# A change to a kernel

A Trainium2 kernel in Tile for eight cores. Each change is traced through the code before it is run; then its result is given, and at the end why.

## The reference

~~~python
import numpy as np
import jax
import jax.numpy as jnp
def _softmax(x, axis=-1):
    return jax.nn.softmax(x, axis=axis)
def _gelu(x):
    return jax.nn.gelu(x, approximate=True)
def _silu(x):
    return jax.nn.silu(x)
def _sigmoid(x):
    return jax.nn.sigmoid(x)
def _layernorm(x, axis=-1, eps=1e-05):
    m = jnp.mean(x, axis=axis, keepdims=True)
    v = jnp.var(x, axis=axis, keepdims=True)
    return (x - m) / jnp.sqrt(v + eps)
def _scatter_add(tgt, idx, src, axis=0):
    return tgt.at[idx].add(src)
def _segment_sum(src, seg, n):
    return jax.ops.segment_sum(src, seg, n)
kernel_name = 'mk_macaron_d1_jaxref_r4_28c420'
def setup_float32(seed: int=0):
    np.random.seed(seed)
    _w = jnp.asarray
    def _L0_attn_setup():
        import jax, jax.numpy as jnp
        import numpy as np
        EMB = 256
        HEADS = 16
        HEADSIZE = EMB // HEADS
        EPS = 1e-05
        def _layernorm(x, g, b):
            m = jnp.mean(x, axis=-1, keepdims=True)
            v = jnp.mean((x - m) ** 2, axis=-1, keepdims=True)
            return (x - m) * jax.lax.rsqrt(v + EPS) * g + b
        key = jax.random.key(0)
        ks = jax.random.split(key, 6)
        B, T = (4, 512)
        s = 1.0 / np.sqrt(EMB)
        return {'x': jax.random.normal(ks[0], (B, T, EMB), dtype=jnp.float32), 'Wk': jax.random.normal(ks[1], (EMB, EMB), dtype=jnp.float32) * s, 'Wq': jax.random.normal(ks[2], (EMB, EMB), dtype=jnp.float32) * s, 'Wv': jax.random.normal(ks[3], (EMB, EMB), dtype=jnp.float32) * s, 'Wo': jax.random.normal(ks[4], (EMB, EMB), dtype=jnp.float32) * s, 'bo': jnp.zeros((EMB,), dtype=jnp.float32), 'kln_g': jnp.ones((HEADSIZE,), dtype=jnp.float32), 'kln_b': jnp.zeros((HEADSIZE,), dtype=jnp.float32), 'qln_g': jnp.ones((HEADSIZE,), dtype=jnp.float32), 'qln_b': jnp.zeros((HEADSIZE,), dtype=jnp.float32)}
    _L0_attn_in = _L0_attn_setup()
    def _L0_ffn_setup():
        import jax, jax.numpy as jnp
        import numpy as np
        B, S, D = (8, 1024, 256)
        E, R, K = (6, 16, 2)
        key = jax.random.key(0)
        ks = jax.random.split(key, 9)
        sc = 0.02
        return {'x': jax.random.normal(ks[0], (B, S, D), jnp.float32), 'base_W': jax.random.normal(ks[1], (D, D), jnp.float32) * sc, 'base_b': jax.random.normal(ks[2], (D,), jnp.float32) * sc, 'shared_A': jax.random.normal(ks[3], (R, D), jnp.float32) * sc, 'shared_B': jax.random.normal(ks[4], (D, R), jnp.float32) * sc, 'routed_A': jax.random.normal(ks[5], (E, R, D), jnp.float32) * sc, 'routed_B': jax.random.normal(ks[6], (E, D, R), jnp.float32) * sc, 'router_W': jax.random.normal(ks[7], (E, D), jnp.float32) * sc, 'router_b': jax.random.normal(ks[8], (E,), jnp.float32) * sc}
    _L0_ffn_in = _L0_ffn_setup()
    _d = {'L0_attn_x': _L0_attn_in['x'], 'L0_attn_Wk': _L0_attn_in['Wk'], 'L0_attn_Wq': _L0_attn_in['Wq'], 'L0_attn_Wv': _L0_attn_in['Wv'], 'L0_attn_Wo': _L0_attn_in['Wo'], 'L0_attn_bo': _L0_attn_in['bo'], 'L0_attn_kln_g': _L0_attn_in['kln_g'], 'L0_attn_kln_b': _L0_attn_in['kln_b'], 'L0_attn_qln_g': _L0_attn_in['qln_g'], 'L0_attn_qln_b': _L0_attn_in['qln_b'], 'L0_ffn_base_W': _L0_ffn_in['base_W'], 'L0_ffn_base_b': _L0_ffn_in['base_b'], 'L0_ffn_shared_A': _L0_ffn_in['shared_A'], 'L0_ffn_shared_B': _L0_ffn_in['shared_B'], 'L0_ffn_routed_A': _L0_ffn_in['routed_A'], 'L0_ffn_routed_B': _L0_ffn_in['routed_B'], 'L0_ffn_router_W': _L0_ffn_in['router_W'], 'L0_ffn_router_b': _L0_ffn_in['router_b']}
    _x0 = _d['L0_attn_x']
    _d['L0_attn_x'] = jax.random.normal(jax.random.fold_in(jax.random.key(0), 1), (1, 4096, 256), dtype=_x0.dtype)
    del _x0
    return _d
def reference_float32(L0_attn_x, L0_attn_Wk, L0_attn_Wq, L0_attn_Wv, L0_attn_Wo, L0_attn_bo, L0_attn_kln_g, L0_attn_kln_b, L0_attn_qln_g, L0_attn_qln_b, L0_ffn_base_W, L0_ffn_base_b, L0_ffn_shared_A, L0_ffn_shared_B, L0_ffn_routed_A, L0_ffn_routed_B, L0_ffn_router_W, L0_ffn_router_b):
    def _L0_attn_ref(x, Wk, Wq, Wv, Wo, bo, kln_g, kln_b, qln_g, qln_b):
        import jax, jax.numpy as jnp
        import numpy as np
        EMB = 256
        HEADS = 16
        HEADSIZE = EMB // HEADS
        EPS = 1e-05
        def _layernorm(x, g, b):
            m = jnp.mean(x, axis=-1, keepdims=True)
            v = jnp.mean((x - m) ** 2, axis=-1, keepdims=True)
            return (x - m) * jax.lax.rsqrt(v + EPS) * g + b
        B, T, E = x.shape
        k = jnp.einsum('bte,fe->btf', x, Wk).reshape(B, T, HEADS, HEADSIZE)
        q = jnp.einsum('bte,fe->btf', x, Wq).reshape(B, T, HEADS, HEADSIZE)
        v = jnp.einsum('bte,fe->btf', x, Wv).reshape(B, T, HEADS, HEADSIZE)
        k = _layernorm(k, kln_g, kln_b)
        q = _layernorm(q, qln_g, qln_b)
        scale = E ** (-0.25)
        q = q * scale
        k = k * scale
        dot = jnp.einsum('bihd,bjhd->bhij', q, k)
        causal = jnp.triu(jnp.ones((T, T), dtype=bool), k=1)
        dot = jnp.where(causal, -jnp.inf, dot)
        att = jax.nn.softmax(dot, axis=-1)
        out = jnp.einsum('bhij,bjhd->bihd', att, v).reshape(B, T, E)
        return jnp.einsum('bte,fe->btf', out, Wo) + bo
    def _L0_ffn_ref(x, base_W, base_b, shared_A, shared_B, routed_A, routed_B, router_W, router_b):
        import jax, jax.numpy as jnp
        import numpy as np
        B, S, D = (8, 1024, 256)
        E, R, K = (6, 16, 2)
        base_out = jax.lax.stop_gradient(jnp.einsum('bsi,oi->bso', x, base_W) + base_b)
        shared_out = jnp.einsum('bsr,or->bso', jnp.einsum('bsi,ri->bsr', x, shared_A), shared_B)
        logits = jnp.einsum('bsi,ei->bse', x, router_W) + router_b
        gate = jax.nn.softmax(logits, axis=-1)
        topk_w, topk_i = jax.lax.top_k(gate, K)
        sparse_w = jnp.sum(jax.nn.one_hot(topk_i, E, dtype=gate.dtype) * topk_w[..., None], axis=-2)
        sparse_w = sparse_w / (jnp.sum(sparse_w, axis=-1, keepdims=True) + 1e-06)
        h = jnp.einsum('bsi,eri->bser', x, routed_A)
        routed_outs = jnp.einsum('bser,eor->bseo', h, routed_B)
        routed_out = jnp.einsum('bseo,bse->bso', routed_outs, sparse_w)
        return base_out + shared_out + routed_out
    x = L0_attn_x
    x = x + 0.5 * _L0_ffn_ref(_layernorm(x, axis=-1), L0_ffn_base_W, L0_ffn_base_b, L0_ffn_shared_A, L0_ffn_shared_B, L0_ffn_routed_A, L0_ffn_routed_B, L0_ffn_router_W, L0_ffn_router_b)
    x = x + _L0_attn_ref(_layernorm(x, axis=-1), L0_attn_Wk, L0_attn_Wq, L0_attn_Wv, L0_attn_Wo, L0_attn_bo, L0_attn_kln_g, L0_attn_kln_b, L0_attn_qln_g, L0_attn_qln_b)
    x = x + 0.5 * _L0_ffn_ref(_layernorm(x, axis=-1), L0_ffn_base_W, L0_ffn_base_b, L0_ffn_shared_A, L0_ffn_shared_B, L0_ffn_routed_A, L0_ffn_routed_B, L0_ffn_router_W, L0_ffn_router_b)
    return x
_drawn_inputs = setup_float32
def setup_float32(seed=0):
    import zlib
    import numpy as np
    out = dict(_drawn_inputs(seed))
    spreads = {'L0_attn_bo': (0.0, 0.1),
     'L0_attn_kln_g': (1.0, 0.6),
     'L0_attn_kln_b': (0.0, 2.0),
     'L0_attn_qln_g': (1.0, 0.6),
     'L0_attn_qln_b': (0.0, 2.0)}
    factors = {'L0_attn_Wk': 2.803,
     'L0_attn_Wq': 2.767,
     'L0_ffn_routed_A': 3.387,
     'L0_ffn_routed_B': 3.393,
     'L0_ffn_router_W': 4.249,
     'L0_ffn_router_b': 8.0}
    for name, (base, spread) in spreads.items():
        noise = np.random.default_rng([zlib.crc32(name.encode()), seed]).standard_normal(out[name].shape)
        drawn = base * np.exp(spread * noise) if base else spread * noise
        out[name] = jnp.asarray(drawn.astype(out[name].dtype))
    for name, factor in factors.items():
        out[name] = (out[name] * factor).astype(out[name].dtype)
    return out
def setup_inputs():
    return {k: jnp.asarray(v).astype(jnp.bfloat16) for k, v in setup_float32(0).items()}
def reference(**inputs):
    out = reference_float32(**{k: v.astype(jnp.float32) for k, v in inputs.items()})
    return jax.tree.map(lambda v: v.astype(jnp.bfloat16), out)
~~~

## The kernel

This version passes the check below. Parts that the changes do not touch are left out, as marked.

~~~python
import concourse.bass as bass
import concourse.tile as tile
from concourse import mybir
F32 = mybir.dt.float32
F16 = mybir.dt.float16
BF16 = mybir.dt.bfloat16
I32 = mybir.dt.int32
U32 = mybir.dt.uint32
ALU = mybir.AluOpType
ACTF = mybir.ActivationFunctionType
AX = mybir.AxisListType
GROUP = [list(range(8))]
# ... lines 13 to 16 left out
def kernel(tc, ins, outs):
# ... lines 18 to 25 left out
        tc.psum_pool(name="ps", bufs=1) as ps,
    ):
        MB = ps.tile([128, 512], F32, name="MB")
        ACC = ps.tile([128, 512], F32, name="ACC")
        def b16(bank):
            return bank.bitcast(BF16)
# ... lines 32 to 38 left out
        ball = cp.tile([128, 256], BF16, name="ball")
# ... lines 40 to 44 left out
        bob = cp.tile([128, 256], BF16, name="bob")
# ... lines 46 to 54 left out
        for t, nm in enumerate(("L0_attn_Wq", "L0_attn_Wk", "L0_attn_Wv")):
            nc.sync.dma_start(out=wqkv[:, t, :, :], in_=ins[nm].rearrange("(c p) i -> p c i", p=128))
        nc.sync.dma_start(out=ball[112:113, :], in_=ins["L0_ffn_base_b"][:].unsqueeze(0))
        for t, nm in enumerate(("L0_attn_qln_g", "L0_attn_qln_b", "L0_attn_kln_g", "L0_attn_kln_b")):
            nc.sync.dma_start(out=lnp[:, t, :], in_=ins[nm][:].partition_broadcast(128))
        for t, nm in enumerate(("L0_attn_qln_g", "L0_attn_qln_b", "L0_attn_kln_g", "L0_attn_kln_b")):
# ... lines 61 to 70 left out
        hw = [cp.tile([128, 2, 113], BF16, name=f"hw{i}") for i in range(2)] + \
# ... lines 72 to 77 left out
        ident = cp.tile([128, 128], BF16, name="ident")
        nc.gpsimd.memset(ident[:], 0.0)
        nc.gpsimd.affine_select(out=ident[:], in_=ident[:], pattern=[[-1, 128]], compare_op=ALU.not_equal,
                                fill=1.0, base=0, channel_multiplier=1)
        iota6 = cp.tile([128, 1, 6], F32, name="iota6")
# ... lines 83 to 86 left out
        nc.gpsimd.affine_select(out=perm[:], in_=perm[:], pattern=[[-16, 2], [-32, 4], [-1, 16]],
                                compare_op=ALU.not_equal, fill=1.0, base=0, channel_multiplier=1)
        cent = cp.tile([128, 2, 4, 16], BF16, name="cent")
        nc.gpsimd.memset(cent[:], -1.0 / 16)
        nc.gpsimd.affine_select(out=cent[:], in_=cent[:], pattern=[[-16, 2], [-32, 4], [0, 16]],
                                compare_op=ALU.is_ge, fill=0.0, base=0, channel_multiplier=1)
        nc.gpsimd.affine_select(out=cent[:], in_=cent[:], pattern=[[16, 2], [32, 4], [0, 16]],
                                compare_op=ALU.is_ge, fill=0.0, base=15, channel_multiplier=-1)
        nc.vector.tensor_tensor(cent[:], cent[:], perm[:], ALU.add)
        vones = cp.tile([128, 4, 4, 8], BF16, name="vones")
        nc.gpsimd.memset(vones[:], 1.0 / 16)
        nc.gpsimd.affine_select(out=vones[:], in_=vones[:], pattern=[[0, 4], [0, 4], [-16, 8]],
                                compare_op=ALU.is_ge, fill=0.0, base=0, channel_multiplier=1)
        nc.gpsimd.affine_select(out=vones[:], in_=vones[:], pattern=[[0, 4], [0, 4], [16, 8]],
                                compare_op=ALU.is_ge, fill=0.0, base=15, channel_multiplier=-1)
        for cmp_ in (1, -1):
            nc.gpsimd.affine_select(out=vones[:], in_=vones[:], pattern=[[cmp_, 4], [-cmp_, 4], [0, 8]],
                                    compare_op=ALU.is_ge, fill=0.0, base=0, channel_multiplier=0)
        sel = cp.tile([32, 4, 8, 16], BF16, name="sel")
        nc.gpsimd.memset(sel[:], 0.0)
        nc.gpsimd.affine_select(out=sel[:], in_=sel[:], pattern=[[-8, 4], [-1, 8], [0, 16]],
                                compare_op=ALU.not_equal, fill=1.0, base=0, channel_multiplier=1)
        tile16 = cp.tile([16, 8, 16], BF16, name="tile16")
        nc.gpsimd.memset(tile16[:], 0.0)
        nc.gpsimd.affine_select(out=tile16[:], in_=tile16[:], pattern=[[0, 8], [-1, 16]],
                                compare_op=ALU.not_equal, fill=1.0, base=0, channel_multiplier=1)
# ... lines 113 to 122 left out
        wrhs = cp.tile([128, 2, 374], BF16, name="wrhs")
# ... lines 124 to 135 left out
        class Norm:
            def __init__(self, dsts, srcs, use_act):
                self.d, self.s, self.act, self.T = dsts, srcs, use_act, len(srcs)
                T = self.T
                self.st = wp.tile([128, T, 6], F32, name=f"st{T}")
                self.mv = wp.tile([128, T, 2], F32, name=f"mv{T}")
                self.rs = wp.tile([128, T], F32, name=f"rs{T}")
            def stats(self):
# ... lines 144 to 147 left out
                if self.act:
                    nc.scalar.activation(self.rs[:], self.mv[:, :, 1], ACTF.Ln, bias=epsc[:])
                    nc.scalar.activation(self.rs[:], self.rs[:], ACTF.Exp, scale=-0.5)
                else:
                    nc.vector.tensor_scalar(self.rs[:], self.mv[:, :, 1], EPS, None, ALU.add)
                    nc.gpsimd.tensor_tensor(self.rs[:], self.rs[:], mhalf[:].to_broadcast([128, self.T]), ALU.pow)
            def apply(self):
                for t in range(self.T):
                    nc.vector.tensor_scalar(self.d[t], self.s[t], self.mv[:, t, 0:1], self.rs[:, t:t + 1],
                                            ALU.subtract, ALU.mult)
        class Gate:
            def __init__(self, i, pms, use_act):
                T = len(pms)
# ... lines 161 to 170 stand in the diff
                T, lg, mx, ix, ex = self.T, self.lg, self.mx, self.ix, self.ex
                for t in range(T):
                    nc.vector.tensor_tensor(lg[:, t, 0:6], self.pms[t][:, 112:118], rb[:], ALU.add)
                for t in range(T):
                    nc.vector.max(mx[:, t, :], lg[:, t, :])
                nc.vector.tensor_tensor(ex[:], lg[:, :, 0:6], mx[:, :, 0:1].to_broadcast([128, T, 6]), ALU.subtract)
                if self.act:
                    nc.scalar.activation(ex[:], ex[:], ACTF.Exp)
                else:
# ... lines 180 to 195 stand in the diff
                    nc.vector.scalar_tensor_tensor(
                        hw[self.i][:, t, 0:112].rearrange("p (e r) -> p e r", r=16),
                        self.pms[t][:, 0:112].rearrange("p (e r) -> p e r", r=16), zz[:, t, 2:3],
                        nm[:, t, :].unsqueeze(2).to_broadcast([128, 7, 16]), ALU.mult, ALU.mult)
        x1 = [cp.tile([128, 256], F32, name=f"x1_{g}") for g in range(4)]
# ... lines 201 to 208 stand in the diff
                self.xh2 = wp.tile([128, 2, 256], BF16, name="xhB")
# ... lines 210 to 237 stand in the diff
                                     start=False, stop=True, skip_group_check=True)
            def residual(self):
                for t in range(2):
                    g = 2 * self.pc + t
                    nc.vector.scalar_tensor_tensor(x1[g][:], self.pms[t][:, 0:256], 0.5, x_in[:, g, :],
                                                   ALU.mult, ALU.add)
# ... lines 244 to 254 stand in the diff
            for t in range(3):
                rhs = cent if t < 2 else perm
                for kc in range(2):
                    for ic in range(2):
                        nc.tensor.matmul(T[3 + t][:, 256 * ic + 128 * kc:256 * ic + 128 * kc + 128],
                                         wqkv[:, t, kc, 128 * ic:128 * ic + 128],
                                         rhs[:].rearrange("p h s d -> p (h s d)"), start=True, stop=True)
        def prep_qkv_copy():
            for t in range(3):
                for ic in range(2):
                    srcv = T[3 + t][:, 256 * ic:256 * ic + 256].rearrange("p (k h s) -> p h k s", k=2, h=2)
                    nc.scalar.copy(wqT[:, t, ic, :, :, :], srcv)
        def prep_gb():
            nc.tensor.matmul(MB[:, 0:4], tile16[:].rearrange("p s d -> p (s d)"), lncol[:], start=True, stop=True)
            nc.vector.tensor_scalar(gb[:], MB[:, 0:4], 0.25, None, ALU.mult)
# ... lines 270 to 284 left out
        def bound2():
            nc.vector.tensor_tensor(bs[:, 4:5], bs[:, 4:5], bs[:, 5:6], ALU.add)
            nc.vector.scalar_tensor_tensor(bs[:, 6:7], bs[:, 3:4], 4.0, bs[:, 4:5], ALU.mult, ALU.add)
            nc.vector.tensor_scalar(bs[:, 6:7], bs[:, 6:7], -0.25, None, ALU.mult)
            nc.vector.scalar_tensor_tensor(negu[:], bs[:, 0:1], -1.0 / 16, bs[:, 6:7], ALU.mult, ALU.add)
            nc.vector.tensor_scalar(flag[:], bs[0:1, 6:7], -32.0, None, ALU.is_lt)
        def fill(i):
            nc.vector.tensor_scalar(rqk[i][:, :, 0, :], rqk[i][:, :, 1, :], negu[0:64, :], None, ALU.mult)
        class Qkv:
            def __init__(self, pc, q, k, v, var, bcq, bck):
                self.pc, self.b, self.var, self.bc = pc, (q, k, v), var, (bcq, bck)
                self.rhs = [x2T[pc][:, ic, :, :].rearrange("p t k -> p (t k)") for ic in range(2)]
                self.sq = wp.tile([128, 2, 512], BF16, name="sq")
                self.lv = wp.tile([32, 256], F32, name="lv")
                self.rstd = wp.tile([32, 256], F16, name="rstd")
                self.qc = wp.tile([128, 2, 512], F32, name="qc")
            def mm(self, t):
                for h in range(2):
                    for ic in range(2):
                        nc.tensor.matmul(self.b[t][:, 256 * h:256 * h + 256],
                                         wqT[:, t, ic, h, :, :].rearrange("p k s -> p (k s)"), self.rhs[ic],
                                         start=(ic == 0), stop=(ic == 1))
            def sq_act(self, t):
                nc.scalar.activation(self.sq[:, t, :], self.b[t], ACTF.Square)
            def copy(self, t):
                nc.vector.tensor_copy(self.qc[:, t, :], self.b[t])
            def sq_dve(self, t):
# ... lines 312 to 322 stand in the diff
                for h in range(2):
                    nc.tensor.matmul(self.bc[t][:, 256 * h:256 * h + 256],
                                     sel[:, 2 * t + h, :, :].rearrange("p s d -> p (s d)"), self.rstd[:],
                                     start=True, stop=True)
            def scale(self, t):
                nc.vector.scalar_tensor_tensor(sqk[self.pc][:, :, t, :],
                                               self.qc[:, t, :].rearrange("p (h n) -> p h n", h=2),
                                               gb[:, 2 * t:2 * t + 1],
                                               self.bc[t].rearrange("p (h n) -> p h n", h=2), ALU.mult, ALU.mult)
            def shift(self, t, on_act):
                dst = sqk[self.pc][:, :, t, :]
                if on_act:
                    nc.scalar.activation(dst, dst, ACTF.Identity, bias=gb[:, 2 * t + 1:2 * t + 2])
                else:
                    nc.vector.tensor_scalar(dst, dst, gb[:, 2 * t + 1:2 * t + 2], None, ALU.add)
        def exchange_qkv(pc):
            with tc.collective(replica_groups=GROUP, shared_outs=[rqk[pc][:], rv[pc][:]], sems=2,
                               stream="main") as cc:
                s0, s1 = cc.sems
                n1 = cc.remote_dma_broadcast_einops(
                    rv[pc][:], sv[pc][:], remote_sem=s1, rearrange="R (S d) h n -> S (h d) R n", sizes={"S": 8})
                n0 = 0
                for h in range(2):
                    n0 += cc.remote_dma_broadcast_einops(
                        rqk[pc][32 * h:32 * h + 16, :, :, :].rearrange("d r t n -> d r (t n)"),
                        sqk[pc][:, h, :, :].rearrange("p t n -> p (t n)"),
                        remote_sem=s0, rearrange="R (S d) f -> S d R f", sizes={"S": 8})
                cc.wait_inc(s1, n1, acquire=[rv[pc][:]])
                cc.wait_inc(s0, n0, acquire=[rqk[pc][:]])
        def vprep(pc, bank):
            V = b16(bank)[:, 0:512].rearrange("p (j d) -> p j d", j=16)
            for j in range(16):
                g, r = j // 8, j % 8
                nc.tensor.transpose(V[:, j, :], rv[pc][:, r, 128 * g:128 * g + 128], ident[0:32, 0:32])
            nc.vector.tensor_copy(vaug[pc][:, :, :, 0:16], V.rearrange("p j (h d) -> p j h d", h=2))
        def true_max(pc):
            band = cp.tile([128, 15 * 128], BF16, name=f"band{pc}")
            nc.gpsimd.memset(band[:], 0.0)
            nc.gpsimd.affine_select(out=band[:], in_=band[:], pattern=[[-1, 15 * 128]], compare_op=ALU.is_ge,
                                    fill=-3.0e38, base=7 * 128, channel_multiplier=1)
# ... lines 363 to 366 left out
            for gi in range(2):
                g = 2 * pc + gi
                for h in range(2):
                    with tc.For_i(0, 8) as r:
# ... lines 371 to 388 left out
                        nc.vector.tensor_reduce(maxs[:, 2 * gi + h, bass.ds(r, 1)], mx8[:, 0:2 * g + 2],
                                                axis=AX.X, op=ALU.max)
# ... lines 391 to 394 left out
            ns = cp.tile([32, 128], BF16, name=f"ns{pc}")
# ... lines 396 to 398 left out
            for gi in range(2):
                for h in range(2):
                    j = 8 * (2 * gi + h)
                    nc.sync.dma_start(out=rqk[pc][32 * h + 16:32 * h + 17, :, 0, 128 * gi:128 * gi + 128],
                                      in_=nd[j:j + 8, :].unsqueeze(0))
        def guard(pc):
            with tc.If(unsafe == 1, preferred_fallthrough_block=False):
                true_max(pc)
            nc.sync.dma_start(out=rqk2[pc][64:128, :, :, :], in_=rqk[pc][:])
# ... lines 408 to 411 left out
                nc.gpsimd.tensor_copy(wop[:, fc, :, :, :], wo[:, fc, :].rearrange("p (r h d) -> p h r d", r=8, h=2))
        def prep_wo_pe(bank):
            for fc in range(2):
                for h in range(2):
                    nc.tensor.matmul(bank[:, 256 * h + 128 * fc:256 * h + 128 * fc + 128],
# ... lines 417 to 423 stand in the diff
            return src[p:p + 17, r0 + lo:r0 + lo + w, 0, 128 * (g % 2):128 * (g % 2) + 128]
        def kap(b, h, rep):
            g, r = b // 8, b % 8
            src, p = (rqk2[g // 2], 64 + 32 * h) if rep else (rqk[g // 2], 32 * h)
            return src[p:p + 17, r, 1, 128 * (g % 2):128 * (g % 2) + 128]
        def vap(b, h):
            g, r = b // 8, b % 8
            return vaug[g // 2][:, (g % 2) * 8 + r, h, :]
        chunks = []
        for m in range(8):
            d = 4 * m
            D = [[(m, h, d, 0, 4)] for h in range(2)]
# ... lines 436 to 448 stand in the diff
        done_count = {m: 0 for m in range(8)}
        started = set()
        def halves_of(lo, w):
            res = []
            for half in range(2):
                a, b = max(lo, 2 * half), min(lo + w, 2 * half + 2)
                if a < b:
                    res.append((half, a - 2 * half, a - lo, b - a))
            return res
        total = {m: sum(len(halves_of(lo, w)) for c in chunks for bank in c for (mm, h, b, lo, w) in bank if mm == m)
                 for m in range(8)}
        def do_s(n):
            S = S_[n % 2]
            widths = []
            used = {0: 0, 1: 0}
# ... lines 464 to 470 stand in the diff
                                     start=True, stop=True, tile_position=((64 if rep else 0) + 32 * h, 0))
                    o += 128 * w
# ... lines 473 to 502 stand in the diff
                    o += 128 * w
                    if done_count[m] == total[m]:
                        finish_m(m)
        def finish_m(m):
            g, half = m // 2, m % 2
# ... lines 508 to 527 stand in the diff
            if last:
                nc.scalar.activation(rl[:], ov[:, :, 1, :], ACTF.Ln)
                nc.scalar.activation(rl[:], rl[:], ACTF.Exp, scale=-1.0)
            else:
                nc.vector.reciprocal(rl[:], ov[:, :, 1, :])
            nc.vector.tensor_tensor(on[:], ov[:, :, 0, :], rl[:], ALU.mult)
            yield 1
            po = MB[:, 0:256]
            for h in range(2):
                nc.tensor.matmul(po, on[:, h, :], woT[:, h, :], start=(h == 0), stop=(h == 1))
            x2 = wp.tile([128, 256], F32, name="x2")
            nc.vector.tensor_tensor(x2[:], po, x1b[g][:], ALU.add)
            xh = wp.tile([128, 256], BF16, name="xh")
            nrm = Norm([xh[:]], [x2[:]], last)
# ... lines 542 to 576 stand in the diff
                item[0] -= 1
                while item[0] <= 0:
                    try:
                        item[0] = next(item[1])
# ... lines 581 to 588 stand in the diff
            fb.lora()
# ... lines 590 to 603 stand in the diff
                    q.sq_dve(t)
# ... lines 605 to 628 stand in the diff
                n1a.stats()
# ... lines 630 to 636 stand in the diff
                nc.scalar.copy(ball[0:112, :], T[5][0:112, 0:256])
                prep_qkv_pe()
                ga = fa.gate(True)
                ga.select()
                ga.weigh()
# ... lines 642 to 708 stand in the diff
                do_av(*a)
            while bg:
                pump()
~~~

## The check

Each version is built for the chip and then run in the instruction-level simulator with its race detector on. The run must end, and the outputs must be finite and agree with the reference within bounds. A version can fail by a data race, a semaphore race, a deadlock, NaN or inf, wrong values, a read of memory that it has not written, or a refusal by the build. The simulator fills memory that was never written with NaN and refuses most reads of bytes that still belong to an earlier tile. Tile gives a tile its slot at its first write; tiles of one tag take their slots in the order in which the code first writes them, while other ready work may be reordered; a deadlock over slots is found when the kernel is built.

## Change 1, to the kernel above

~~~diff
--- before.py
+++ after.py
@@ -161,10 +161,8 @@
                 self.i, self.pms, self.act, self.T, self.lg = i, pms, use_act, T, lgp[i]
                 self.mx = wp.tile([128, T, 8], F32, name=f"mx{T}")
                 self.ix = wp.tile([128, T, 8], U32, name=f"ix{T}")
-                self.fx = wp.tile([128, T, 2], F32, name=f"fx{T}")
                 self.ex = wp.tile([128, T, 6], F32, name=f"ex{T}")
-                self.oh = wp.tile([128, T, 6], F32, name=f"oh{T}")
-                self.oh2 = wp.tile([128, T, 6], F32, name=f"oh2{T}")
+                self.oh = wp.tile([128, T, 2, 6], F32, name=f"oh{T}")
                 self.nm = wp.tile([128, T, 7], F32, name=f"nm{T}")
                 self.zz = wp.tile([128, T, 3], F32, name=f"zz{T}")
             def select(self):
@@ -180,16 +178,14 @@
                     nc.gpsimd.tensor_tensor(ex[:], ebase[:].to_broadcast([128, T, 6]), ex[:], ALU.pow)
                 for t in range(T):
                     nc.vector.max_index(ix[:, t, :], mx[:, t, :], lg[:, t, :])
-                nc.vector.tensor_copy(self.fx[:], ix[:, :, 0:2])
-                iot = iota6[:].to_broadcast([128, T, 6])
-                nc.vector.tensor_tensor(self.oh[:], iot, self.fx[:, :, 0:1].to_broadcast([128, T, 6]), ALU.is_equal)
-                nc.vector.tensor_tensor(self.oh2[:], iot, self.fx[:, :, 1:2].to_broadcast([128, T, 6]), ALU.is_equal)
-                nc.vector.tensor_tensor(self.oh[:], self.oh[:], self.oh2[:], ALU.add)
+                nc.vector.tensor_tensor(self.oh[:], iota6[:].unsqueeze(1).to_broadcast([128, T, 2, 6]),
+                                        ix[:, :, 0:2].unsqueeze(3).to_broadcast([128, T, 2, 6]), ALU.is_equal)
             def weigh(self):
-                T, ex, nm, zz = self.T, self.ex, self.nm, self.zz
+                T, ex, nm, zz, oh = self.T, self.ex, self.nm, self.zz, self.oh
+                nc.vector.tensor_tensor(oh[:], oh[:], ex[:].unsqueeze(2).to_broadcast([128, T, 2, 6]), ALU.mult)
                 nc.vector.tensor_reduce(zz[:, :, 0:1], ex[:], axis=AX.X, op=ALU.add)
-                nc.vector.tensor_tensor(nm[:, :, 0:6], ex[:], self.oh[:], ALU.mult)
-                nc.vector.tensor_reduce(zz[:, :, 1:2], nm[:, :, 0:6], axis=AX.X, op=ALU.add)
+                nc.vector.tensor_reduce(zz[:, :, 1:2], oh[:], axis=AX.XY, op=ALU.add)
+                nc.vector.tensor_tensor(nm[:, :, 0:6], oh[:, :, 0, :], oh[:, :, 1, :], ALU.add)
                 nc.vector.scalar_tensor_tensor(nm[:, :, 6:7], zz[:, :, 0:1], 1e-6, zz[:, :, 1:2], ALU.mult, ALU.add)
                 nc.vector.reciprocal(zz[:, :, 2:3], nm[:, :, 6:7])
                 for t in range(T):
@@ -201,8 +197,8 @@
         x1b = [cp.tile([128, 256], F32, name=f"x1b_{g}") for g in range(4)]
         x2T = [cp.tile([128, 2, 2, 128], BF16, name=f"x2T_{i}") for i in range(2)]
         class Ffn1:
-            def __init__(self, pc, tr, tr2, pms):
-                self.pc, self.tr, self.tr2, self.pms = pc, tr, tr2, pms
+            def __init__(self, pc, trs, hcol, pms):
+                self.pc, self.trs, self.hT_ps, self.pms = pc, trs, hcol, pms
                 self.xh = wp.tile([128, 2, 256], BF16, name="xhA")
                 self.xhT = wp.tile([128, 2, 2, 128], BF16, name="xhT")
                 self.hT = wp.tile([128, 256], BF16, name="hT2")
@@ -210,28 +206,28 @@
             def norm1(self):
                 return Norm([self.xh[:, t, :] for t in range(2)], [x_in[:, 2 * self.pc + t, :] for t in range(2)],
                             True)
-            def _transpose(self, tr, xh, dst, split):
+            def _transpose(self, trs, xh, dst, engs):
                 for ic in range(2):
                     for t in range(2):
-                        nc.tensor.transpose(tr[:, 256 * ic + 128 * t:256 * ic + 128 * t + 128],
+                        nc.tensor.transpose(trs[ic][:, 128 * t:128 * t + 128],
                                             xh[:, t, 128 * ic:128 * ic + 128], ident[:])
-                if split:
-                    nc.scalar.copy(dst[:, 0, :, :], tr[:, 0:256].rearrange("p (t k) -> p t k", t=2))
-                    nc.vector.tensor_copy(dst[:, 1, :, :], tr[:, 256:512].rearrange("p (t k) -> p t k", t=2))
-            def tr_in(self, split):
-                self._transpose(self.tr, self.xh, self.xhT, split)
+                for ic in range(2):
+                    engs[ic](dst[:, ic, :, :], trs[ic].rearrange("p (t k) -> p t k", t=2))
+            def tr_in(self, *engs):
+                self._transpose(self.trs, self.xh, self.xhT, engs)
             def mm(self):
-                for t in range(2):
-                    for ic in range(2):
-                        nc.tensor.matmul(self.pms[t][:, 0:374], self.xhT[:, ic, t, :], wrhs[:, ic, :],
-                                         start=(ic == 0), stop=(ic == 1))
+                for lo, hi in ((256, 374), (0, 256)):
+                    for t in range(2):
+                        for ic in range(2):
+                            nc.tensor.matmul(self.pms[t][:, lo:hi], self.xhT[:, ic, t, :], wrhs[:, ic, lo:hi],
+                                             start=(ic == 0), stop=(ic == 1))
             def gate(self, use_act):
                 return Gate(self.pc, [pm[:, 256:374] for pm in self.pms], use_act)
             def tr_h(self):
                 for t in range(2):
-                    nc.tensor.transpose(self.tr2[0:113, 512 + 128 * t:640 + 128 * t], hw[self.pc][:, t, :], ident[:])
+                    nc.tensor.transpose(self.hT_ps[0:113, 128 * t:128 * t + 128], hw[self.pc][:, t, :], ident[:])
             def copy_h(self, eng):
-                eng(self.hT[0:113, :], self.tr2[0:113, 512:768])
+                eng(self.hT[0:113, :], self.hT_ps[0:113, :])
             def lora(self):
                 for t in range(2):
                     nc.tensor.matmul(self.pms[t][:, 0:256], self.hT[0:113, 128 * t:128 * t + 128], ball[0:113, :],
@@ -244,11 +240,8 @@
             def norm2(self, use_act):
                 return Norm([self.xh2[:, t, :] for t in range(2)], [x1[2 * self.pc + t][:] for t in range(2)],
                             use_act)
-            def tr_out(self, tr, split):
-                self._transpose(tr, self.xh2, x2T[self.pc], split)
-            def add_bo(self):
-                for t in range(2):
-                    nc.gpsimd.tensor_tensor(x1b[2 * self.pc + t][:], x1[2 * self.pc + t][:], bob[:], ALU.add)
+            def tr_out(self, trs, *engs):
+                self._transpose(trs, self.xh2, x2T[self.pc], engs)
         wqT = cp.tile([128, 3, 2, 2, 2, 64], BF16, name="wqT")
         gb = cp.tile([128, 4], F32, name="gb")
         def prep_qkv_pe():
@@ -312,11 +305,12 @@
                 nc.vector.tensor_tensor(self.sq[:, t, :], self.qc[:, t, :], self.qc[:, t, :], ALU.mult)
             def copy_v(self, eng):
                 eng(sv[self.pc][:], self.b[2].rearrange("p (h n) -> p h n", h=2))
+            def sum_sq(self, t):
+                for j in (2 * t, 2 * t + 1):
+                    nc.tensor.matmul(self.var[0:32, 0:256], vones[:, j, :, :].rearrange("p a b -> p (a b)"),
+                                     self.sq[:, t, 256 * (j % 2):256 * (j % 2) + 256],
+                                     start=(j == 0), stop=(j == 3))
             def rs(self):
-                for t in range(4):
-                    nc.tensor.matmul(self.var[0:32, 0:256], vones[:, t, :, :].rearrange("p a b -> p (a b)"),
-                                     self.sq[:, t // 2, 256 * (t % 2):256 * (t % 2) + 256],
-                                     start=(t == 0), stop=(t == 3))
                 nc.scalar.activation(self.lv[:], self.var[0:32, 0:256], ACTF.Ln, bias=epsc[0:32, :])
                 nc.scalar.activation(self.rstd[:], self.lv[:], ACTF.Exp, scale=-0.5)
             def spread(self, t):
@@ -417,7 +411,6 @@
                                      wop[:, fc, h, :, :].rearrange("p r d -> p (r d)"), ident[:],
                                      start=True, stop=True)
             nc.vector.tensor_copy(woT[:], bank.rearrange("p (h o) -> p h o", h=2))
-        NARROW = 3
         def qap(m, h, lo, w, rep):
             g, r0 = m // 2, 4 * (m % 2)
             src, p = (rqk2[g // 2], 64 + 32 * h) if rep else (rqk[g // 2], 32 * h)
@@ -436,13 +429,8 @@
             E = [[(m, h, d + 1, 1, 3), (m, h, d + 3, 3, 1)] for h in range(2)]
             Hf = [[(m, h, d + 2, 2, 2)] for h in range(2)]
             full = [[(m, h, b, 0, 4)] for b in range(d) for h in range(2)]
-            if m < NARROW:
-                chunks += [D, E, Hf]
-                width = 2
-            else:
-                chunks += [D + Hf[:1], E + Hf[1:]]
-                width = 3
-            chunks += [full[i:i + width] for i in range(0, len(full), width)]
+            chunks += [D + Hf[:1], E + Hf[1:]]
+            chunks += [full[i:i + 3] for i in range(0, len(full), 3)]
         accs = {}
         osend = [cp.tile([64, 1024], BF16, name=f"osend{i}") for i in range(4)]
         orcv = [cp.tile([128, 4, 128], BF16, name=f"orcv{i}") for i in range(4)]
@@ -464,7 +452,7 @@
             for i, bank in enumerate(chunks[n]):
                 o = 0
                 h0 = bank[0][1]
-                rep = used[h0] > 0
+                rep = n >= 3 and used[h0] > 0
                 used[h0] += 1
                 for (m, h, b, lo, w) in bank:
                     nc.tensor.matmul(S[:, i, o:o + 128 * w], kap(b, h, rep), qap(m, h, lo, w, rep),
@@ -473,30 +461,34 @@
                 widths.append(o)
             P = ppool.tile([128, 1536], BF16, name="P")
             off = sum(widths)
-            if widths == [256, 256]:
-                nc.scalar.activation(P[:, 0:off].rearrange("p (a b) -> p a b", a=2), S[:, 0:2, 0:256], ACTF.Exp)
-            else:
-                nc.scalar.activation(P[:, 0:off], S[:].rearrange("p a b -> p (a b)")[:, 0:off], ACTF.Exp)
-            o = 0
+            nc.scalar.activation(P[:, 0:off], S[:].rearrange("p a b -> p (a b)")[:, 0:off], ACTF.Exp)
+            offs, o = [], 0
             for bank in chunks[n]:
                 for (m, h, b, lo, w) in bank:
                     if b >= 4 * m:
-                        nc.gpsimd.affine_select(out=P[:, o:o + 128], in_=P[:, o:o + 128], pattern=[[1, 128]],
-                                                compare_op=ALU.is_ge, fill=0.0, base=0, channel_multiplier=-1)
+                        offs.append(o)
                     o += 128 * w
+            for cls in (0, 384):
+                mine = [f for f in offs if f % 512 == cls]
+                if mine:
+                    k = len(mine)
+                    blk = P[:].rearrange("p (a b) -> p a b", b=512)[:, mine[0] // 512:mine[0] // 512 + k, cls:cls + 128]
+                    nc.gpsimd.affine_select(out=blk, in_=blk, pattern=[[0, k], [1, 128]], compare_op=ALU.is_ge,
+                                            fill=0.0, base=0, channel_multiplier=-1)
             return P
         def do_av(n, P):
             o = 0
             for bank in chunks[n]:
                 for (m, h, b, lo, w) in bank:
                     if m not in accs:
-                        accs[m] = ACC[:, 256 * (m % 2):256 * (m % 2) + 256]
+                        a = ACC[:, 256 * (m % 2):256 * (m % 2) + 256]
+                        accs[m] = (a, MB[:, 0:256] if m == 7 else a)
                     for (half, c0, po_, hwid) in halves_of(lo, w):
                         cg = h + 2 * half
                         first = (m, cg) not in started
                         started.add((m, cg))
                         done_count[m] += 1
-                        nc.tensor.matmul(accs[m][32 * cg:32 * cg + 32, 128 * c0:128 * c0 + 128 * hwid], vap(b, h),
+                        nc.tensor.matmul(accs[m][half][32 * cg:32 * cg + 32, 128 * c0:128 * c0 + 128 * hwid], vap(b, h),
                                          P[:, o + 128 * po_:o + 128 * (po_ + hwid)], start=first,
                                          stop=(done_count[m] > total[m] - 4),
                                          tile_position=(0, 32 * cg), skip_group_check=True)
@@ -508,20 +500,25 @@
             a = accs[m]
             for q in range(2):
                 (nc.scalar.copy if m == 7 and q else nc.vector.tensor_copy)(
-                    osend[g][:, 512 * half + 256 * q:512 * half + 256 * q + 256], a[64 * q:64 * q + 64, :])
+                    osend[g][:, 512 * half + 256 * q:512 * half + 256 * q + 256], a[q][64 * q:64 * q + 64, :])
             if half:
                 bg.append([1, tail(g)])
-        xs = [cp.tile([128, 256], BF16, name=f"xs{g}") for g in range(4)]
-        xg = [cp.tile([128, 8, 256], BF16, name=f"xg{g}") for g in range(4)]
+        xs = [cp.tile([128, 2 if g == 3 else 1, 128 if g == 3 else 256], BF16, name=f"xs{g}") for g in range(4)]
+        xg = [[cp.tile([128, 8, 128 if g == 3 else 256], BF16, name=f"xg{g}{j}") for j in range(2 if g == 3 else 1)]
+              for g in range(4)]
+        state = {"second": False}
         def tail(g):
             last = g == 3
+            while not state["second"]:
+                yield 1
+            nc.gpsimd.tensor_tensor(x1b[g][:], x1[g][:], bob[:], ALU.add)
             with tc.collective(replica_groups=GROUP, shared_outs=[orcv[g][:]], sems=1, stream="main") as cc:
                 (s,) = cc.sems
                 n = cc.remote_dma_broadcast_einops(
                     orcv[g][:], osend[g][:], remote_sem=s,
                     rearrange="R (q d) (S n) -> S (R d) q n", sizes={"S": 8, "d": 16})
                 cc.wait_inc(s, n, acquire=[orcv[g][:]])
-            yield 4 if g else 14
+            yield 4
             ov = orcv[g][:].rearrange("p (h o) n -> p h o n", o=2)
             on = wp.tile([128, 2, 128], BF16, name="on")
             rl = wp.tile([128, 2, 128], F32, name="rl")
@@ -542,35 +539,45 @@
             nrm.stats()
             nrm.apply()
             yield 3
-            tp = b16(MB[:])[:, 0:256]
+            tps = [b16(MB[:])[:, 0:128], b16(ACC[:])[:, 0:128] if last else b16(MB[:])[:, 128:256]]
             for ic in range(2):
-                nc.tensor.transpose(tp[:, 128 * ic:128 * ic + 128], xh[:, 128 * ic:128 * ic + 128], ident[:])
+                nc.tensor.transpose(tps[ic], xh[:, 128 * ic:128 * ic + 128], ident[:])
             xT = wp.tile([128, 2, 128], BF16, name="xT3")
-            nc.vector.tensor_copy(xT[:], tp.rearrange("p (c n) -> p c n", c=2))
-            yield 1
-            pm = ACC[:] if last else MB[:]
             for ic in range(2):
-                nc.tensor.matmul(pm[:, 0:374], xT[:, ic, :], wrhs[:, ic, :], start=(ic == 0), stop=(ic == 1))
+                (nc.scalar.copy if last and ic else nc.vector.tensor_copy)(xT[:, ic, :], tps[ic])
+            yield 1
+            pm = MB[:]
+            for lo, hi in ((256, 374), (0, 256)):
+                for ic in range(2):
+                    nc.tensor.matmul(pm[:, lo:hi], xT[:, ic, :], wrhs[:, ic, lo:hi], start=(ic == 0), stop=(ic == 1))
             gt = Gate(2 + g % 2, [pm[:, 256:374]], last)
             gt.select()
             gt.weigh()
             x2b = wp.tile([128, 256], F32, name="x2b")
             nc.vector.scalar_tensor_tensor(x2b[:], pm[:, 0:256], 0.5, x2[:], ALU.mult, ALU.add)
             yield 4
-            ht = b16(MB[:])[:, 0:128]
+            ht = b16(ACC[:] if last else MB[:])[:, 0:128]
             nc.tensor.transpose(ht[0:113, :], hw[2 + g % 2][:, 0, :], ident[:])
             hT = wp.tile([128, 128], BF16, name="hT")
             (nc.scalar.copy if last else nc.vector.tensor_copy)(hT[0:113, :], ht[0:113, :])
             yield 1
-            pl = MB[:, 0:256]
-            nc.tensor.matmul(pl, hT[0:113, :], ball[0:113, :], start=True, stop=True)
-            nc.vector.scalar_tensor_tensor(xs[g][:], pl, 0.5, x2b[:], ALU.mult, ALU.add)
-            yield 1
-            with tc.collective(replica_groups=GROUP, shared_outs=[xg[g][:]], sems=1, stream="main") as cc:
-                (s,) = cc.sems
-                n = cc.remote_dma_broadcast_einops(xg[g][:], xs[g][:], remote_sem=s, repeat="R p f -> S p R f")
-                cc.wait_inc(s, n, acquire=[xg[g][:]])
-            nc.sync.dma_start(out=out.rearrange("o (g r p) d -> g p (o r) d", g=4, r=8)[g], in_=xg[g][:])
+            ov = out.rearrange("o (g r p) d -> g p (o r) d", g=4, r=8)[g]
+            parts = 2 if last else 1
+            w = 256 // parts
+            pls = [MB[:], ACC[:]]
+            for j in range(parts):
+                pl = pls[j][:, 0:w]
+                nc.tensor.matmul(pl, hT[0:113, :], ball[0:113, w * j:w * j + w], start=True, stop=True)
+                nc.vector.scalar_tensor_tensor(xs[g][:, j, :], pl, 0.5, x2b[:, w * j:w * j + w], ALU.mult, ALU.add)
+            yield 1
+            with tc.collective(replica_groups=GROUP, shared_outs=[a[:] for a in xg[g]], sems=parts,
+                               stream="main") as cc:
+                ns = [cc.remote_dma_broadcast_einops(xg[g][j][:], xs[g][:, j, :], remote_sem=cc.sems[j],
+                                                     repeat="R p f -> S p R f") for j in range(parts)]
+                for j in range(parts):
+                    cc.wait_inc(cc.sems[j], ns[j], acquire=[xg[g][j][:]])
+            for j in range(parts):
+                (nc.sync, nc.scalar)[j].dma_start(out=ov[:, :, w * j:w * j + w], in_=xg[g][j][:])
         bg = []
         def pump():
             for item in list(bg):
@@ -581,8 +588,8 @@
                     except StopIteration:
                         bg.remove(item)
                         break
-        def second_piece(gt):
-            fb.tr2 = b16(X[:])
+        def second_piece():
+            fb.hT_ps = b16(S_[1][:, 0, :])[:, 0:256]
             fb.tr_h()
             fb.copy_h(nc.vector.tensor_copy)
             yield 1
@@ -590,14 +597,15 @@
             fb.residual()
             n2 = fb.norm2(False)
             n2.stats()
+            yield 1
+            vprep(0, MB[:])
             n2.apply()
-            fb.add_bo()
-            yield 3
-            fb.tr_out(b16(X[:]), False)
-            nc.vector.tensor_copy(x2T[1][:], b16(X[:])[:, 0:512].rearrange("p (c t k) -> p c t k", c=2, t=2))
-            yield 1
-            q = Qkv(1, X[:], Y[:], MB[:], MB[:], X[:], Y[:])
-            for t in range(3):
+            fill(1)
+            yield 2
+            fb.tr_out([b16(MB[:])[:, 0:256], b16(MB[:])[:, 256:512]], nc.vector.tensor_copy, nc.vector.tensor_copy)
+            yield 1
+            q = Qkv(1, MB[:], MB[:], MB[:], MB[:], MB[:], MB[:])
+            for t in (0, 1, 2):
                 q.mm(t)
                 if t < 2:
                     q.copy(t)
@@ -605,24 +613,30 @@
                 else:
                     q.copy_v(nc.vector.tensor_copy)
                 yield 1
-            yield 2
+            q.sum_sq(0)
+            q.sum_sq(1)
+            yield 1
             q.rs()
             yield 1
             for t in range(2):
                 q.spread(t)
                 q.scale(t)
                 q.shift(t, False)
-            yield 2
+                yield 1
             exchange_qkv(1)
-            yield 1
             prep_wo_pe(MB[:])
             yield 4
             guard(1)
+            vprep(1, MB[:])
+            state["second"] = True
         with tc.manual_schedule():
             with tc.psum_pool(name="p1", bufs=1) as p1:
                 T = [p1.tile([128, 512], F32, name=f"T{i}") for i in range(6)]
-                fa = Ffn1(0, b16(T[0][:]), b16(T[0][:]), [T[1][:], T[2][:]])
-                fb = Ffn1(1, b16(T[0][:]), None, [MB[:], ACC[:]])
+                act, dve = nc.scalar.copy, nc.vector.tensor_copy
+                fa = Ffn1(0, [b16(T[0][:])[:, 0:256], b16(T[5][:])[:, 0:256]], b16(T[0][:])[:, 512:768],
+                          [T[1][:], T[2][:]])
+                fb = Ffn1(1, [b16(T[0][:])[:, 0:256], b16(T[0][:])[:, 256:512]], None,
+                          [MB[:], ACC[:]])
                 n1a = fa.norm1()
                 n1b = fb.norm1()
                 prep_ffn_pe()
@@ -630,7 +644,7 @@
                 nc.vector.tensor_copy(wrhs[:, :, 256:374], T[4][:, 0:236].rearrange("p (c o) -> p c o", c=2))
                 nc.scalar.copy(wrhs[:, :, 0:256], T[3][:].rearrange("p (c o) -> p c o", c=2))
                 n1a.apply()
-                fa.tr_in(True)
+                fa.tr_in(act, dve)
                 fa.mm()
                 n1b.stats()
                 prep_b_pe()
@@ -642,67 +656,52 @@
                 prep_qkv_copy()
                 fa.tr_h()
                 prep_gb()
-                fa.copy_h(nc.scalar.copy)
+                fa.copy_h(act)
                 n1b.apply()
                 fa.lora()
-                fb.tr_in(True)
                 fa.residual()
-                fb.mm()
+                fb.tr_in(act, act)
                 n2a = fa.norm2(True)
                 n2a.stats()
+                fb.mm()
+                n2a.apply()
+                fa.tr_out([b16(T[0][:])[:, 0:256], b16(T[1][:])[:, 0:256]], act, dve)
                 bound1()
-                n2a.apply()
-                fa.tr_out(b16(T[0][:]), True)
                 qa = Qkv(0, T[3][:], T[4][:], T[5][:], T[1][:], T[2][:], T[0][:])
                 for t in range(2):
                     qa.mm(t)
                     qa.sq_act(t)
                     qa.copy(t)
+                    if t:
+                        bound2()
+                qa.sum_sq(0)
+                qa.sum_sq(1)
                 qa.mm(2)
                 qa.rs()
-                bound2()
                 fill(0)
-                qa.copy_v(nc.scalar.copy)
-                gtb = fb.gate(True)
-                gtb.select()
                 for t in range(2):
                     qa.spread(t)
+                qa.copy_v(act)
                 qa.scale(0)
                 qa.shift(0, True)
                 qa.scale(1)
                 qa.shift(1, False)
                 exchange_qkv(0)
+                gtb = fb.gate(True)
+                gtb.select()
                 gtb.weigh()
-                fill(1)
-                fa.add_bo()
                 prep_wo()
                 unsafe = nc.values_load(flag[0:1, 0:1], min_val=0, max_val=1,
                                         skip_runtime_bounds_check_because="0 or 1")
                 guard(0)
-            bg.append([1, second_piece(gtb)])
+            bg.append([1, second_piece()])
             pend = []
-            wide = [c[0][0][0] >= NARROW for c in chunks].index(True)
-            with tc.psum_pool(name="p2", bufs=1, reuse_waits="tile") as p2:
-                S_ = [p2.tile([128, 2, 512], F32, name=f"S2{i}") for i in range(2)]
-                X = p2.tile([128, 512], F32, name="X")
-                Y = p2.tile([128, 512], F32, name="Y")
-                for n in range(wide):
-                    P = do_s(n)
-                    if n == 1:
-                        vprep(0, Y[:])
-                    pend.append((n, P))
-                    if len(pend) > 2:
-                        do_av(*pend.pop(0))
-                    pump()
-            first4 = [c[0][0][0] for c in chunks].index(4)
             with tc.psum_pool(name="p3", bufs=1, reuse_waits="tile") as p3:
                 S_ = [p3.tile([128, 3, 512], F32, name=f"S3{i}") for i in range(2)]
-                for n in range(wide, len(chunks)):
-                    if n == first4:
-                        vprep(1, MB[:])
+                for n in range(len(chunks)):
                     P = do_s(n)
                     pend.append((n, P))
-                    if len(pend) > 2:
+                    while len(pend) > (3 if n < 5 else 2):
                         do_av(*pend.pop(0))
                     pump()
             for a in pend:
~~~

### Trace

1. The diff in order.
   - Gate: `fx`/`oh2` go; tag `oh{T}` becomes [128,T,2,6]; select and weigh are rewritten.
   - Ffn1: transpose targets become a list `trs`; `mm` is split into columns 256:374, then 0:256; `hT_ps` replaces `tr2`; `add_bo` goes.
   - Qkv: `sum_sq` is taken out of `rs`.
   - Chunks: always three banks; `rep` only from n=3; mask calls merged.
   - AV: m=7 puts half 1 in `MB[:, 0:256]`.
   - Tail: waits for `state["second"]`, adds `bo` itself, and splits the last output in two.
   - `second_piece`: lives in MB, ACC and S_[1], and does both vpreps and `fill(1)`.
   - Driver: pool p2 goes, p1 work is reordered, and up to four P tiles live early.

2. Gate shapes. `iota6` is [128,1,6]; `unsqueeze(1)` gives [128,1,1,6], broadcast to [128,T,2,6]. `ix[:, :, 0:2].unsqueeze(3)` is [128,T,2,1]. One input is F32 and the other U32: is that legal? The Trainium skill's VectorE page says integer operands are converted to FP32, exact below 2^24, and the indices are at most 7. `oh*ex` summed over XY gives the two kept weights, and the sum of the two slots gives `nm[0:6]`. These are the old values. `ex` is written in select before weigh reads it.

3. Split `mm` against `lora`. The second pass, columns 0:256 with `start=True`, clears the bits of the whole bank but not the data, so the gate columns 256:374 keep their values. After it the bits of 0:256 are set, and `lora` with `start=False` adds there. Had the order been reversed, the bits of 0:256 would have been cleared before `lora`; they are not. For fb the banks are MB and ACC: `prep_gb`'s `start=True` into MB precedes `fb.mm()`, and the next printed writer of MB is `lora` itself.

4. p1 banks. `fa.tr_in` uses T0 and T5. `ball` reads T5 later, after `prep_b_pe`, and `prep_qkv_pe` writes T5 after that. `fa.tr_out` writes T1 bytes 0:512 after `fa.residual()` and after `ga.weigh()` took the columns 256:374 of T1. `qa.var` is T1 and its first matmul has `start=True` (j=0). `spread` goes to T2 and T0, both spent by then. `sum_sq(0)` and `sum_sq(1)` are adjacent, so j=0..3 is one unbroken group. `bound1` moves, and its body is left out; `bound2` still follows it, and `fill(0)` follows `bound2`.

5. Chunk counts: m=0 gives 2; m=1 2+3; m=2 2+6; m=3 2+8; m=4 2+11; m=5 2+14; m=6 2+16; m=7 2+19. Starts: 0, 2, 7, 15, 25, 38, 54, 72; the end is 93.

6. `second_piece` by pump. n=0: `tr_h` into S_[1] bank 0 and `copy_h`, ahead of `do_s(1)`. n=1: `lora`, `residual`, stats. n=2: `vprep(0, MB)`, apply, `fill(1)`. n=4: `tr_out`. n=5, 6, 7: q, k, v in MB, each copied out before the next. n=8: `sum_sq`. n=9: `rs`. n=10 and 11: spread. n=12: exchange and `prep_wo_pe`. n=16: `guard(1)`, `vprep(1)`, `second` true. Does var in MB survive from n=8 to n=9? Tails only yield until `second`, and AV uses MB for m=7 alone, so nothing intervenes.

7. First readers. With `3 if n < 5`, the first `do_av` is at n=3, after vprep(0) at n=2 and after `fb.residual` read ACC at n=1. m=4 first needs `rqk[1]`, `rqk2[1]` at n=25 and `vaug[1]` at n=27; all are produced by n=16. `fill(1)` at n=2 precedes the exchange at n=12, whose `shared_outs` name the same `rqk[1]`.

8. Masks. D+Hf: offsets 0, 512, 1024; class 0 has k=3. E+Hf: 0, 384, 512, 896, 1024; class 0 has k=3, class 384 has 384 and 896, k=2. Blocks in each class are consecutive from `mine[0] // 512`. Value x−p ≥ 0 is the former rule. The exp covers exactly `off` columns: every bank but the last is full, so the flat read meets no gap.

9. Row tiles. Within a chunk each S bank holds one h and one `rep`, so two row tiles never write one bank in the same chunk. For n<3 two banks share a row tile, which is harmless. m=0 has no full chunks, and `rqk2[0]` is written by `guard(0)` before the loop.

10. m=7 in MB: can tail(2) trample it? m=5 ends at chunk 53, its AV runs at n=55, and the tail starts in that pump. Yields 4, 1, 3, 1, 4, 1 put its last MB use, `pl`, at n=69. The first m=7 AV is at n=74. Tail(1) starts at n=26 and is long over. So the half 1 partial sums in partitions 64–127 of MB meet no other `start=True`. `finish_m(7)` reads `a[1][64:128, :]`, matching cg 2 and 3. Tail(3) starts only after that read.

11. Tails 0 and 1. Tail(0) starts at n=16 and ends near n=31; tail(1) starts at n=26. Both use MB, but every MB value is copied out before a yield: `po` to x2, `tps` to xT, `pm` to gate and x2b, `ht` to hT, `pl` to xs. x2 of tail 0 is read last at n=25, and tail 1 writes its own at n=31. Interleaving is closed.

12. Last tail. `pm` in MB is read by gate and x2b, then `ht` goes in ACC, then `pls` in MB and ACC. Widths are 128 each; `xg[3][j]` is [128,8,128]; two semaphores, each with its own wait and acquire. The `x1b` add is SBUF only, on GpSimd, and both `x1` sources exist once `second` holds.

13. P slots. At n=3 three P tiles are pending when the fourth is first written, where the former code held three in all. If `ppool` had three slots, P3's first write would need the release by `do_av(0)`, traced after it. The `ppool` declaration is left out, so the count is not visible and no failure follows from the printed lines.

14. Weighing. No printed line yields a fault. The riskiest new access is m=7's accumulation in MB, closed by the pump count (n=69 against n=74). The residual doubts are P slots and the body of `bound1`. A pass is the forecast; a slot deadlock at build would be the likeliest alternative.

Verdict before the run: it passes the check (chance of passing: 75 in 100).

### Result

The version passed the check.

## Why change 1 passed

A near version gave wrong values:

~~~text
AssertionError: relative error 7.579063e-02 > 2e-2
assert 0.07579062608107773 < 0.02
~~~

From that version to this one:

~~~diff
--- before.py
+++ after.py
@@ -590,4 +590,5 @@
                         break
         def second_piece():
+            fb.hT_ps = b16(S_[1][:, 0, :])[:, 0:256]
             fb.tr_h()
             fb.copy_h(nc.vector.tensor_copy)
@@ -635,5 +636,5 @@
                 fa = Ffn1(0, [b16(T[0][:])[:, 0:256], b16(T[5][:])[:, 0:256]], b16(T[0][:])[:, 512:768],
                           [T[1][:], T[2][:]])
-                fb = Ffn1(1, [b16(T[0][:])[:, 0:256], b16(T[0][:])[:, 256:512]], b16(MB[:])[:, 748:1004],
+                fb = Ffn1(1, [b16(T[0][:])[:, 0:256], b16(T[0][:])[:, 256:512]], None,
                           [MB[:], ACC[:]])
                 n1a = fa.norm1()
~~~

The easiest place to break is the PSUM bank of `fb.tr_h()`. `fb.pms` is `[MB[:], ACC[:]]`. `fb.mm()` leaves the product with `wrhs[:, ic, 0:256]` in columns 0:256 of each, with the accumulate bits set, and `lora` adds there with `start=False`. Between the two, `tr_h` issues bf16 PE transposes.

The deciding rule is the Trainium skill's PSUM page: a PE transpose of 2-byte elements clears the whole bank's bits as `first_mm` does, leaves data it does not write, and a later matmul without `first_mm` overwrites where a bit is clear.

The near version had `b16(MB[:])[:, 748:1004]`. That is fp32 columns 374:502, free of the 374 used columns, so no bytes overlap. The bank is still MB, so both transposes, over four quadrants, clear the bits of MB's columns 0:256, and `lora` for t=0 replaces the partial sum. For t=1 it still adds in ACC. `x1[2]` loses a term and stays finite. The place of `fb.hT_ps` is all that differs between the two versions, so this is the fault behind `relative error 7.579063e-02 > 2e-2`.

`fb.hT_ps = b16(S_[1][:, 0, :])[:, 0:256]` puts the transposes in another bank, used at n=0 before `do_s(1)` writes it. No printed writer touches MB between `fb.mm()` and `lora`. The kernel before the change was protected by `fb.tr2 = b16(X[:])`.

On a chip. No chip run of this version is shown, and a pass in the simulator leaves that open.

The trace in hindsight. The forecast was right. Step 3 decided it: the second `mm` pass leaves the bits of 0:256 set, and "the next printed writer of MB is `lora` itself"; step 6 places `tr_h` in S_[1] bank 0. The trace did not say that a transpose clears a bank's bits, which is what makes that placement necessary.

Recounted: chunk starts 0, 2, 7, 15, 25, 38, 54, 72, end 93; `guard(1)` at n=16; tail(2)'s last MB matmul at n=69, first m=7 AV at n=74.

Step 13 rested on the left-out `ppool` declaration and steps 4 and 14 on the left-out body of `bound1`; the pass settles both doubts for this build.

To carry over. When a change moves a bf16 PE transpose between a matmul and a later `start=False` matmul, check that it lands in a different PSUM bank from the open sum, because free columns of the same bank do not protect the accumulate bits.
